# Convolution, attention and top-two mixture of experts over eight 56x56 images

A Trainium2 kernel in raw Bass, and a series of changes to it. Each change is traced through the code, then its result is given.

The kernel pipelines eight images of seven 448-token chunks through numbered bodies, and `LAG` says how many bodies each stage runs behind or ahead of attention. In the bodies sync issues the plain loads and stores, gpsimd scatters tokens into `sorted_x` and gathers expert results from `sorted_y`, and tensor, scalar and vector compute in 28 steps per body. `STEPS`, `EXPERT_STEPS`, `COMBINE_AT` and `COMBINED_AT` fix the step at which each of these three does a piece of work. `combines()` names the chunks whose two expert rows are weighted, added to the kept residual, transposed through `ps_y` and stored from `out_s`. Everything across engines is ordered by counted semaphores, most of which start at ONE.

## The inputs

The reference program's inputs, by name, type and shape:

~~~text
x: float32 [8, 64, 56, 56]
L0_conv_weight: float32 [64, 576]
L1_attn_Wq: float32 [64, 64]
L1_attn_bq: float32 [64]
L1_attn_Wk: float32 [64, 64]
L1_attn_bk: float32 [64]
L1_attn_Wv: float32 [64, 64]
L1_attn_bv: float32 [64]
L1_ffn_gate_w: float32 [64, 16]
L1_ffn_gate_b: float32 [16]
L1_ffn_w1: float32 [16, 64, 128]
L1_ffn_w2: float32 [16, 64, 128]
L1_ffn_w3: float32 [16, 128, 64]
~~~

## The kernel

This version passes the check below. Parts that the changes do not touch are left out, as marked.

~~~python
import concourse.bass as bass
from concourse import mybir
from contextlib import ExitStack
f32 = mybir.dt.float32
f32r = mybir.dt.float32r
i32 = mybir.dt.int32
u32 = mybir.dt.uint32
ALU = mybir.AluOpType
ACT = mybir.ActivationFunctionType
AX = mybir.AxisListType
BATCHES, CHANNELS, SIDE = 8, 64, 56
TOKENS = SIDE * SIDE
ROWS = 8
CHUNK = ROWS * SIDE
CHUNKS = TOKENS // CHUNK
ALL = BATCHES * CHUNKS
TILE = 112
PER = CHUNK // TILE
TILES = TOKENS // TILE
PAD = SIDE + 2
TAPS = 9
KERNEL = 3
EXPERTS, HIDDEN, TOP = 16, 128, 2
SLOTS = 128
SORTED_MOST = TOP * TOKENS // SLOTS + EXPERTS - 1
SLICE = -(-SORTED_MOST // CHUNKS)
PAIRS = SLICE // 2
SORTED_TILES = SLICE * CHUNKS
DIGIT = EXPERTS.bit_length() - 1
LAST_PAIRS = -(-(SORTED_MOST - SLICE * (CHUNKS - 1)) // 2)
ALL_PAIRS = PAIRS * (CHUNKS - 1) + LAST_PAIRS
FX_PARTS = ((0, 3), (3, PAIRS))
OCOLS = CHANNELS + 1
GN_EPS, LN_EPS = 1e-5, 1e-5
ONE = 1
ROWS_MOVED = 16 * TOP * PER
assert SLICE % 2 == 0 and TOKENS % CHUNK == 0 and 0 < LAST_PAIRS <= FX_PARTS[0][1]
LAG = {"pre": -CHUNKS, "post": 1, "experts": CHUNKS + 4}
SCATTERS = ((0,), (1, 2, 3), (4, 5, 6), (), (), (), ())
COMBINES = {5: (0, 1), 6: (2, 3), 7: (4, 5), 8: (6,)}
COMBINE_AT, COMBINED_AT = (11, 19, 22), (12, 21, 23)
LATE = ALL + 5
LAST = LATE + 2 * CHUNKS - 1
STEPS = [(2, "pre", "normed"),
         (4, "post", "attended"), (4, "post", "residual"), (4, "post", "norm2"), (4, "pre", "conv"), (4, "pre", "convolved"),
         (6, "held", "hold"), (7, "pre", "tokens"), (7, "post", "apply2"), (8, "post", "turned2"), (8, "pre", "norm1"),
         (10, "post", "gate"), (11, "post", "picked"), (12, "post", "gate_exp"), (12, "pre", "apply1"),
         (13, "post", "gates"), (14, "pre", "turned"), (21, "stats", "stats"),
         (22, "stats", "mean"), (23, "stats", "deviation"), (24, "stats", "variance"), (25, "stats", "scale")]
EXPERT_STEPS = sorted(
    (at + 5 * g, order, name, g) for g in range(PAIRS) for at, order, name in
    ((1, 1, "fx"), (3, 3, "hidden"), (3, 4, "gated"), (5, 0, "turn"), (7, 2, "down")))
NEXT_QUERIES = 0
KEYS = slice(1, CHANNELS)
MAX_FROM, MAX_TO = 2, 25
GROUP = 4
Z_AFTER = 2
PROBS = 6
SHIFT = 26
def wait_apart(engine, sem, value):
    engine.wait_ge(sem, value)
    engine.nop(nofuse=True)
def moved(count, parity):
    return (count + 1 - parity) // 2 * ROWS_MOVED
class Link:
    def __init__(self, engine, sem, start):
        self.engine, self.sem, self.start, self.count = engine, sem, start, 0
    def __call__(self, instruction, apart=False):
        instruction.then_inc(self.sem, 1)
        self.count += 1
        (wait_apart if apart else type(self.engine).wait_ge)(self.engine, self.sem, ONE + self.start + self.count)
class At:
    def __init__(self, u, c):
        self.u, self.c, self.static = u, c, isinstance(c, int)
        self.n = CHUNKS * u + c
        self.attends = 0 <= u < BATCHES
        self.ahead = self.attends and not (u == BATCHES - 1 and self.static and c == CHUNKS - 1)
        self.next_u = u + 1 if self.static and c == CHUNKS - 1 else u
        self.next_c = 0 if self.static and c == CHUNKS - 1 else c + 1
    def index(self, stage):
        return min(max(self.n - LAG[stage], 0), ALL)
    def active(self, stage):
        if stage == "held":
            return self.attends
        if stage == "stats":
            return 0 <= self.u + 2 < BATCHES
        return 0 <= self.n - LAG[stage] < ALL
    def scatters(self):
        return [CHUNKS * (self.u - 1) + c for c in SCATTERS[self.c]] if 0 <= self.u - 1 < BATCHES else []
    def combines(self):
        if self.n >= LATE:
            return [(2, ALL - 2 * CHUNKS + self.n - LATE)] if self.n <= LAST else []
        image, place = (self.u - 3, self.c + CHUNKS) if self.c < 2 else (self.u - 2, self.c)
        chunks = COMBINES[place] if place in COMBINES and 0 <= image < BATCHES - 2 else ()
        return [(slot + 2 - len(chunks), CHUNKS * image + c) for slot, c in enumerate(chunks)]
    def stores(self):
        if self.attends:
            return [self] if self.active("experts") else []
        ends = self.n == ALL + LAG["experts"] - 1
        return [At(*divmod(n, CHUNKS)) for n in range(self.n - 1, self.n + ends) if ALL <= n < ALL + LAG["experts"]]
    def combined_before(self):
        return sum(len(At(*divmod(n, CHUNKS)).combines()) for n in range(self.n))
    def batch(self, stage):
        return (self.n - LAG[stage]) // CHUNKS
    def pair_count(self):
        return LAST_PAIRS if self.static and self.chunk("experts") == CHUNKS - 1 else PAIRS
    def pairs_before(self):
        index = self.index("experts")
        return index // CHUNKS * ALL_PAIRS + index % CHUNKS * PAIRS
    def chunk(self, stage):
        return self.index(stage) - CHUNKS * self.batch(stage)
def alone_pairs():
    bodies = [At(*divmod(n, CHUNKS)) for n in range(ALL, ALL + LAG["experts"])]
    return [(at, pair) for at in bodies for pair in range(at.pair_count())]
def expert_steps(at):
    if at.attends:
# ... lines 117 to 127 left out
def iterations(engine, body):
    for n in range(-CHUNKS - 1, LAST + 1):
        body(At(*divmod(n, CHUNKS)))
def build(nc, x, conv_w, wq, bq, wk, bk, wv, bv, gate_w, gate_b, w1, w2, w3, out):
    def scratch(name, shape):
        return nc.dram_tensor(name, shape, f32, kind="Internal").ap()
# ... lines 134 to 139 left out
    with ctx:
        def sb(name, shape, dt=f32):
            return ctx.enter_context(nc.sbuf_tensor(name, shape, dt))
        def pb(name, shape, dt=f32):
            return ctx.enter_context(nc.psum_tensor(name, shape, dt))
# ... lines 145 to 238 left out
        ps_z = pb("ps_z", [128, 512])
        started = ctx.enter_context(nc.semaphore("started"))
        names = """weights_in w12_in w_twice wt_done wt_ready aug_link aug_ready qk_prod_done qk_hi_ready qk_ready consts pool_chain
            w12_link w12_ready image_in w3_in x_st_in stats_done gn_link gn_mean_ready gn_mean_done gn_dev_ready gn_var_done
            gn_var_ready gn_rstd_ready gn_scale_ready xh_in xg_ready border_ready
            conv_done xconv_ready tt_done tok_ready ln_link ln_var ln_rstd xn_link xn_ready xt_done
            q_done q_ready k_ready
            qa_ready max_done max_red maxneg_ready shiftT_done shift_ready s_done p_ready pv_done
            z_ready outp_done o_link o_used t_out_dma
            ln2_link r_var r_rstd xn2_link r_xn_ready r_t_done r_t_ready logit_done r_link gates_link logit_used gate_d_ready gate_e_ready
            gate_ready picks_ready total_done total_ready rank_done rank_ready rt_link slots_ready experts_ready
            held zeroed scattered0 scattered1 fx_a_in fx_b_in fx_t_done fxT_ready h_done th_ready f_link hid_ready ht_done
            ht_ready y_done fy_ready fy_out0 fy_out1 gathered0 gathered1 tc_in0 tc_in1 c_link c_ready c_t_done out_ready
            stored""".split()
        s = {n: ctx.enter_context(nc.semaphore(n)) for n in names}
        block = ctx.enter_context(nc.Block())
        def cols(c):
            return bass.ds(c * CHUNK, CHUNK)
        def tiles(c):
            return bass.ds(c * PER, PER)
        def wide(ap, shape):
            return ap.to_broadcast(shape)
        def halo(at, half):
            return slice(1 if at.c == 0 and half == 0 else 0, ROWS if at.c == CHUNKS - 1 and half == 1 else ROWS + 1)
        def edges(n):
            return n // CHUNKS * 2 + (1 if n % CHUNKS < CHUNKS - 1 else 2)
        @block.sync
        def _(sp):
            sp.wait_ge(started, 1)
            for half in range(2):
                for c in range(CHUNKS):
                    sp.dma_start(first_image[c][64 * half:64 * half + 64, :], x_v[0, :, c * CHUNK:(c + 1) * CHUNK])\
                        .then_inc(s["image_in"], 16)
            for half in range(2):
                sp.dma_start(raw_w[64 * half:64 * half + 64, :], conv_w).then_inc(s["weights_in"], 16)
            for m, w in enumerate((wq, wk, wv)):
                sp.dma_start(raw_a[:, m, :], w).then_inc(s["weights_in"], 16)
            for to, bias in ((wq_a[:, 0, 0:1], bq), (wk_a[:, 1, 0:1], bk), (wv_a[:, 0, 0:1], bv), (wv_a[:, 1, 0:1], bv)):
                sp.dma_start(to, bias.rearrange("(c a) -> c a", a=1)).then_inc(s["weights_in"], 16)
            sp.dma_start(gate_bb[:], gate_b.rearrange("(a c) -> a c", a=1).partition_broadcast(TILE)
                         .rearrange("p a c -> p (a c)")).then_inc(s["weights_in"], 16)
            for half in range(2):
                sp.dma_start(gate_s[64 * half:64 * half + 64, :], gate_w).then_inc(s["weights_in"], 16)
            def load_halo(b, c, count):
                wait_apart(sp, s["xconv_ready"], ONE + count)
                for half in range(2):
                    rows = halo(At(b - 1, c), half)
                    first = c * ROWS - 1 + half + rows.start
                    sp.dma_start(xh[64 * half:64 * half + 64, rows, :].rearrange("p h w -> p (h w)"),
                                 x_v[b, :, bass.ds(first * SIDE, (rows.stop - rows.start) * SIDE)])\
                        .then_inc(s["xh_in"], 16)
                for half in range(2):
                    sp.dma_start(x_now[64 * half:64 * half + 64, :],
                                 x_v[b, :, bass.ds(c * CHUNK + half * (CHUNK // 2), CHUNK // 2)]).then_inc(s["xh_in"], 16)
            def load_slice(at, part):
                nxt = At(at.next_u, at.next_c) if at.static else None
                active, b, c, count = (at.active("experts"), at.batch("experts"), at.chunk("experts") + 1, PAIRS) \
                    if nxt is None else \
                    (nxt.active("experts"), nxt.batch("experts"), nxt.chunk("experts"), nxt.pair_count())
                first, last = FX_PARTS[part]
                if active and first < count:
                    if part == 0:
                        for parity in range(2):
                            wait_apart(sp, s[f"scattered{parity}"], moved((b + 1) * CHUNKS, parity))
                    if at.active("experts"):
                        wait_apart(sp, s["fx_t_done"], ONE + at.pairs_before() + min(last, at.pair_count()))
                    last = min(last, count)
                    sp.dma_start(fx[:, 2 * first:2 * last, :, :].rearrange("p t a c -> p t (a c)"),
                                 sorted_x[b % 2][bass.ds((c * SLICE + 2 * first) * SLOTS, 2 * (last - first) * SLOTS)]
                                 .rearrange("(t p) c -> p t c", p=SLOTS)).then_inc((s["fx_a_in"], s["fx_b_in"])[part], 16)
            def store_out(k):
                wait_apart(sp, s["out_ready"], ONE + k + 1)
                sp.dma_start(out_v[k // CHUNKS, :, cols(k % CHUNKS)], out_s[:]).then_inc(s["stored"], 16)
            def body(at, following=None):
                if at.active("stats") and at.u > -2:
                    n = at.n + 2 * CHUNKS
                    wait_apart(sp, s["stats_done"], ONE + n)
                    for half in range(2):
                        sp.dma_start(x_st[64 * half:64 * half + 64, :], x_v[at.u + 2, :, cols(at.c)])\
                            .then_inc(s["x_st_in"], 16)
                for _, k in at.combines():
                    if k >= 1:
                        wait_apart(sp, s["c_ready"], ONE + k - 1)
                    sp.dma_start(tc[k % 2][:].rearrange("p a c -> p (a c)"),
                                 kept[bass.ds(k, 1)].rearrange("a p c -> (a p) c")).then_inc(s[f"tc_in{k % 2}"], 16)
                if at.u == -2:
                    sp.wait_ge(s["stats_done"], ONE + CHUNKS)
                    sp.dma_start(w3s[:], w3.rearrange("e h c -> h e c")).then_inc(s["w3_in"], 16)
                    load_halo(0, 0, 0)
                if at.u == -1:
                    for pair in [at.c, at.c + 1] if at.static and at.c == CHUNKS - 1 else [at.c]:
                        wait_apart(sp, s["w12_ready"], ONE + pair)
                        for half in range(2):
                            for m, w in enumerate((w1, w2)):
                                sp.dma_start((th, up)[m][64 * half:64 * half + 64],
                                             w[bass.ds(pair * 2, 2)].rearrange("e c h -> c e h")).then_inc(s["w12_in"], 16)
                if at.active("post"):
                    r = at.index("post")
                    wait_apart(sp, s["o_used"], ONE + r + 1)
                    sp.dma_start(kept[bass.ds(r, 1)].rearrange("a p c -> (a p) c"),
                                 t_now[:].rearrange("p a c -> p (a c)")).then_inc(s["t_out_dma"], 16)
                if at.active("pre") and following is not None:
                    b, c = following
                    load_halo(b, c, at.index("pre") + 1)
                load_slice(at, 0)
                for place, k in at.combines():
                    if place == 0:
                        store_out(k)
                load_slice(at, 1)
                for place, k in at.combines():
                    if place:
                        store_out(k)
                for mine in at.stores():
                    e, b, many = mine.index("experts"), mine.batch("experts"), 2 * mine.pair_count()
                    wait_apart(sp, s["fy_ready"], ONE + mine.pairs_before() + mine.pair_count())
                    if b >= 2:
                        for parity in range(2):
                            wait_apart(sp, s[f"gathered{parity}"], moved((b - 1) * CHUNKS, parity))
                    sp.dma_start(sorted_y[b % 2][bass.ds(mine.chunk("experts") * (SLICE * SLOTS), many * SLOTS)]
                                 .rearrange("(t p) c -> p t c", p=SLOTS), fy[e % 2][:, 0:many, :]).then_inc(s[f"fy_out{e % 2}"], 16)
            for n in range(-CHUNKS - 1, LAST + 1):
                at, nxt = [At(*divmod(m, CHUNKS)) for m in (n, n + 1)]
                body(at, (nxt.u + 1, nxt.c) if n >= -CHUNKS and nxt.u + 1 < BATCHES else None)
            sp.wait_ge(s["stored"], ONE + 16 * ALL)
        @block.gpsimd
        def _(pool):
            g = nc.gpsimd
            for n in names:
                if n not in ("zeroed", "scattered0", "scattered1", "gathered0", "gathered1"):
                    g.sem_inc(s[n], 1)
            g.sem_inc(started, 1)
            pool.wait_ge(started, 1)
            chain = Link(pool, s["pool_chain"], 0)
            chain(g.memset(ident[:], 0.0))
            chain(g.affine_select(out=ident[:], in_=ident[:], compare_op=ALU.not_equal, fill=1.0, base=0,
# ... lines 374 to 405 left out
            for p in range(2):
                for c in range(CHUNKS):
                    many = min(SLICE, 2 * ALL_PAIRS - c * SLICE)
                    for half in range(2):
                        g.dma_start(sorted_x[p][c * SLICE * SLOTS:(c * SLICE + many) * SLOTS, half * CHANNELS:(half + 1) * CHANNELS]
                                    .rearrange("(t p) c -> p t c", p=SLOTS), fy[0][:, 0:many, :])\
                            .then_inc(s["zeroed"], 16)
            pool.wait_ge(s["zeroed"], 4 * 16 * CHUNKS)
            def scatter(m):
                b, c = divmod(m, CHUNKS)
                wait_apart(pool, s["slots_ready"], ONE + b + 1)
                if m >= 2:
                    wait_apart(pool, s[f"scattered{m % 2}"], m // 2 * ROWS_MOVED)
                wait_apart(pool, s["r_xn_ready"], ONE + m + 1)
                if b >= 2:
                    wait_apart(pool, s["fx_a_in"], ONE + (b - 1) * CHUNKS * 16)
                    wait_apart(pool, s["fx_b_in"], ONE + (b - 1) * (CHUNKS - 1) * 16)
                for j in range(c * PER, (c + 1) * PER):
                    for k in range(TOP):
                        g.indirect_dma_start(
                            out=sorted_x[b % 2], out_offset=bass.IndirectOffsetOnAxis(ap=slot[:, b % 4, k, j:j + 1], axis=0),
                            in_=xn2[:, j, :, :].bitcast(f32).rearrange("p a c -> p (a c)"), in_offset=None).then_inc(s[f"scattered{m % 2}"], 16)
            def gather(k):
                b, c = divmod(k, CHUNKS)
                for parity in range(2):
                    wait_apart(pool, s[f"fy_out{parity}"], ONE + ((b + 1) * CHUNKS + 1 - parity) // 2 * 16)
                if k >= 1:
                    wait_apart(pool, s["c_ready"], ONE + k - 1)
                wait_apart(pool, s["slots_ready"], ONE + b + 1)
                for j in range(PER):
                    tile = c * PER + j
                    for m in range(TOP):
                        g.indirect_dma_start(
                            out=got[k % 2][m][:, j, :], out_offset=None, in_=sorted_y[b % 2],
                            in_offset=bass.IndirectOffsetOnAxis(ap=slot[:, b % 4, m, tile:tile + 1], axis=0)).then_inc(s[f"gathered{k % 2}"], 16)
            def norm1(at):
                wait_apart(pool, s["ln_var"], ONE + at.index("pre") + 1)
                g.tensor_tensor(ln_s[:, 3, :], ln_s[:, 2, :], minus_half[0:TILE, :], ALU.pow).then_inc(s["ln_rstd"], 1)
            def norm2(at):
                wait_apart(pool, s["r_var"], ONE + at.index("post") + 1)
                g.tensor_tensor(ln2_s[:, 3, :], ln2_s[:, 2, :], minus_half[0:TILE, :], ALU.pow).then_inc(s["r_rstd"], 1)
            def body(at):
                early = at.scatters() if at.c else []
                early = early[:1] if at.attends else early
                for m in early:
                    scatter(m)
                if at.active("post"):
                    norm2(at)
                if at.active("pre"):
                    norm1(at)
                for _, k in At(*divmod(at.n + 1, CHUNKS)).combines():
                    gather(k)
                for m in at.scatters()[len(early):]:
                    scatter(m)
                if at.active("stats") and at.static and at.c == CHUNKS - 1:
                    wait_apart(pool, s["gn_var_ready"], ONE + at.u + 3)
                    g.tensor_tensor(gn_rstd[:], gn_var[:], minus_half[:, 0:1], ALU.pow).then_inc(s["gn_rstd_ready"], 1)
            iterations(pool, body)
        @block.scalar
        def _(act):
            a = nc.scalar
            act.wait_ge(started, 1)
            def normed(at):
                n = at.index("pre")
                act.wait_ge(s["gn_scale_ready"], ONE + at.batch("pre") + 1)
                act.wait_ge(s["xh_in"], ONE + (n + 1) * 64)
                act.wait_ge(s["conv_done"], ONE + n)
                parts = [(slice(64 * half, 64 * half + 64), halo(at, half)) for half in range(2)] \
                    if at.c in (0, CHUNKS - 1) else [(slice(0, 128), slice(0, ROWS + 1))]
# ... lines 475 to 478 left out
            def hold(at):
                wait_apart(act, s["o_used"], ONE + at.n)
                a.activation(tok_held[:], tok[:, tiles(at.c), :], ACT.Copy).then_inc(s["held"], 1)
            def tokens(at):
                n = at.index("pre")
                if at.attends:
                    act.wait_ge(s["held"], ONE + at.n + 1)
                wait_apart(act, s["tt_done"], ONE + n + 1)
                a.activation(tok[:, tiles(at.c), :].rearrange("p (h j) c -> p h j c", h=2),
                             ps_y[0:TILE, 0:PER * CHANNELS].rearrange("p (j h c) -> p h j c", j=2, h=2), ACT.Copy)\
                    .then_inc(s["tok_ready"], 1)
            def turned(at):
                n = at.index("pre")
                act.wait_ge(s["xt_done"], ONE + n + 1)
                a.activation(k_a[at.batch("pre") % 2][:, cols(at.c)], ps_y[:, 0:CHUNK], ACT.Copy).then_inc(s["k_ready"], 1)
            def turned2(at):
                r = at.index("post")
                act.wait_ge(s["r_t_done"], ONE + r + 1)
                act.wait_ge(s["logit_done"], ONE + r)
                a.activation(xn2T[:], ps_y[:, 0:CHUNK], ACT.Copy).then_inc(s["r_t_ready"], 1)
            def gate_exp(at):
                r = at.index("post")
                act.wait_ge(s["gate_d_ready"], ONE + r + 1)
                act.wait_ge(s["gate_ready"], ONE + r)
                a.activation(gate_e[:], gate_d[:], ACT.Exp).then_inc(s["gate_e_ready"], 1)
            def combined(k):
                act.wait_ge(s["c_t_done"], ONE + k + 1)
                act.wait_ge(s["stored"], ONE + k * 16)
                a.activation(out_s[:], ps_y[0:CHANNELS, 0:CHUNK], ACT.Copy).then_inc(s["out_ready"], 1)
            def expert(at, name, pair):
                f = at.pairs_before() + pair
                if name == "fx":
                    act.wait_ge(s["fx_t_done"], ONE + f + 1)
                    act.wait_ge(s["h_done"], ONE + f)
                    a.activation(fxT[:], ps_z[:, 0:2 * SLOTS], ACT.Copy).then_inc(s["fxT_ready"], 1)
                elif name == "hidden":
                    act.wait_ge(s["h_done"], ONE + f + 1)
                    act.wait_ge(s["hid_ready"], ONE + f)
                    a.activation(th[:], (ps_x if at.attends else ps_s[f % 2])[:].rearrange("p (t m h) -> p t m h", t=2, m=2)[:, :, 0, :],
                                 ACT.Tanh, scale=0.5).then_inc(s["th_ready"], 1)
                elif name == "turn":
                    act.wait_ge(s["ht_done"], ONE + f + 1)
                    act.wait_ge(s["y_done"], ONE + f)
                    a.activation(hidT[:], (ps_z if at.attends else ps_m[0])[:, 0:2 * SLOTS], ACT.Copy).then_inc(s["ht_ready"], 1)
                elif name == "down":
                    act.wait_ge(s["y_done"], ONE + f + 1)
                    if pair == 0:
                        act.wait_ge(s[f"fy_out{at.index('experts') % 2}"], ONE + at.index("experts") // 2 * 16)
                    a.activation(fy[at.index("experts") % 2][:, 2 * pair:2 * pair + 2, :],
                                 (ps_x if at.attends else ps_m[1])[:, 0:2 * CHANNELS].rearrange("p (t c) -> p t c", c=CHANNELS),
                                 ACT.Copy, scale=0.5).then_inc(s["fy_ready"], 1)
            events = {"normed": normed, "hold": hold, "tokens": tokens, "turned": turned,
                      "turned2": turned2, "gate_exp": gate_exp}
            def next_queries(n):
                act.wait_ge(s["q_done"], ONE + n + 1)
                a.activation(q_a[:, bass.ds(n % 2, 1), :].rearrange("p a c -> p (a c)"), ps_y[:, 0:CHUNK], ACT.Copy)\
                    .then_inc(s["qa_ready"], 1)
            def next_shift(n):
                wait_apart(act, s["shiftT_done"], ONE + n + 1)
                a.activation(q_a[0:1, bass.ds(n % 2, 1), :].rearrange("p a c -> p (a c)"), ps_y[0:1, 0:CHUNK], ACT.Copy)\
                    .then_inc(s["shift_ready"], 1)
            def body(at):
                experts = expert_steps(at)
                for i in range(TILES):
                    if at.attends:
                        act.wait_ge(s["s_done"], ONE + at.n * TILES + (i + 1))
                        a.activation(prob[(at.n * TILES + i) % PROBS][:], ps_s[i % 2][0:TILE, 0:CHUNK], ACT.Exp).then_inc(s["p_ready"], 1)
                    if i == Z_AFTER and at.active("post"):
                        act.wait_ge(s["pv_done"], ONE + at.index("post") * TILES + TILES)
                        act.wait_ge(s["outp_done"], ONE + at.index("post"))
                        a.activation(z_s[:], ps_o[:, 0:CHUNK], ACT.Copy).then_inc(s["z_ready"], 1)
                    for step, stage, name in STEPS:
                        if step == i and name in events and at.active(stage):
                            events[name](at)
                    for place, k in at.combines():
                        if i == COMBINED_AT[place]:
                            combined(k)
                    for step, name, mine, pair in experts:
                        if step == i:
                            expert(mine, name, pair)
                    if i == NEXT_QUERIES and at.ahead:
                        next_queries(at.n + 1)
                    if i == SHIFT and at.ahead:
                        next_shift(at.n + 1)
                if at.u == -1 and at.static and at.c == CHUNKS - 1:
                    next_queries(0)
                    next_shift(0)
            iterations(act, body)
        @block.vector
        def _(dve):
# ... lines 569 to 610 left out
            def stats(at):
# ... lines 612 to 616 left out
                else:
                    dve.wait_ge(s["x_st_in"], ONE + (n - CHUNKS + 1) * 32)
                    v.bn_stats(gn_stats[:, bass.ds(at.c, 1), :].rearrange("p a b -> p (a b)"), x_st[:]).then_inc(s["stats_done"], 1)
                if not (at.static and at.c == CHUNKS - 1):
                    return
# ... lines 622 to 624 left out
            def last_of_image(event):
                return lambda at: event(at.u + 2) if at.static and at.c == CHUNKS - 1 else None
# ... lines 627 to 652 left out
            def norm1(at):
                n = at.index("pre")
                dve.wait_ge(s["tok_ready"], ONE + n + 1)
                layer_norm(Link(dve, s["ln_link"], n * 5), tok[:, tiles(at.c), :], "ln_var", ln_c, ln_s)
# ... lines 657 to 673 left out
            def reduces(n, which):
                for m in which:
                    dve.wait_ge(s["max_done"], ONE + n * TILES + (m + 1))
                    v.tensor_reduce(max_part[:, m % PER, m // PER:m // PER + 1],
                                    ps_m[m % 2][0:TILE, 0:CHUNK], AX.X, ALU.max).then_inc(s["max_red"], 1)
            def max_total(n):
                dve.wait_ge(s["max_red"], ONE + (n + 1) * TILES)
                dve.wait_ge(s["shiftT_done"], ONE + n)
                v.tensor_reduce(max_neg[:], max_part[:], AX.X, ALU.max, negate=True).then_inc(s["maxneg_ready"], 1)
            def attended(at):
                r = at.index("post")
# ... lines 685 to 696 left out
            def norm2(at):
                r = at.index("post")
                dve.wait_ge(s["o_used"], ONE + r + 1)
                layer_norm(Link(dve, s["ln2_link"], r * 5), t_now[:], "r_var", ln2_c, ln2_s)
# ... lines 701 to 741 left out
            def route_pick(b):
                dve.wait_ge(s["gate_ready"], ONE + (b + 1) * CHUNKS)
                v.tensor_tensor(picks[:], pick1[:], pick2[:], ALU.add).then_inc(s["picks_ready"], 1)
            def route_total(b, link):
                dve.wait_ge(s["total_done"], ONE + b + 1)
                v.tensor_copy(flat3(in_tile), ps_y[0:TILE, 0:EXPERTS * TILES]).then_inc(s["total_ready"], 1)
                dve.wait_ge(s["total_ready"], ONE + b + 1)
# ... lines 749 to 761 left out
            def route_start(b, link):
                link(v.tensor_tensor(upto[:], upto[:], run_start[:].unsqueeze(2).to_broadcast([TILE, EXPERTS, TILES]), ALU.add))
            def route_slot(b, link, m):
                link(v.tensor_tensor(picks[:], (pick1, pick2)[m][:], upto[:], ALU.mult))
                link(v.tensor_reduce(slot_f[:, m, :], picks[:].rearrange("p e t -> p t e"), AX.X, ALU.add))
            def route_slots(b, link):
                v.tensor_copy(slot[:, b % 4, :, :], slot_f[:]).then_inc(s["slots_ready"], 1)
                dve.wait_ge(s["slots_ready"], ONE + b + 1)
            def route_experts(b, link, part):
# ... lines 771 to 784 left out
            ROUTE = {15: route_total, 16: route_rank, 17: route_runs, 18: route_start, 19: lambda b, l: route_slot(b, l, 0),
# ... lines 786 to 788 left out
            def expert(at, name, pair):
                f = at.pairs_before() + pair
                if name == "gated":
                    dve.wait_ge(s["th_ready"], ONE + f + 1)
                    both = (ps_x if at.attends else ps_s[f % 2])[:].rearrange("p (t m h) -> p t m h", t=2, m=2)
                    v.scalar_tensor_tensor(out=up[:], in0=th[:], scalar=1.0, in1=both[:, :, 0, :],
                                           op0=ALU.add, op1=ALU.mult).then_inc(s["f_link"], 1)
                    dve.wait_ge(s["f_link"], ONE + f + 1)
                    dve.wait_ge(s["ht_done"], ONE + f)
                    v.tensor_tensor(hid[:], up[:], both[:, :, 1, :], ALU.mult).then_inc(s["hid_ready"], 1)
            def combine(k):
                b, c = divmod(k, CHUNKS)
                dve.wait_ge(s[f"gathered{k % 2}"], (k // 2 + 1) * ROWS_MOVED)
                dve.wait_ge(s[f"tc_in{k % 2}"], ONE + (k // 2 + 1) * 16)
                link = Link(dve, s["c_link"], k * 2)
                first, second = got[k % 2]
                for m in range(TOP):
                    last = v.tensor_tensor(got[k % 2][m][:], got[k % 2][m][:], gates[:, b % 4, m, tiles(c)].unsqueeze(2)
                                           .to_broadcast([TILE, PER, CHANNELS]), ALU.mult)
                link(last)
                link(v.tensor_tensor(first[:], first[:], second[:], ALU.add))
                dve.wait_ge(s["c_t_done"], ONE + k)
                v.tensor_tensor(t_out[:, :, 0:CHANNELS], tc[k % 2][:], first[:], ALU.add).then_inc(s["c_ready"], 1)
            events = {"normed": border, "convolved": conv, "norm1": norm1,
                      "apply1": apply1, "residual": attended, "norm2": norm2, "apply2": apply2, "picked": gate,
                      "gates": gates_of,
                      "stats": stats, "deviation": last_of_image(deviation), "scale": last_of_image(scale)}
            def body(at):
                routes = at.static and at.c == 0 and at.active("post")
                b = at.batch("post")
                done = 0
                link = Link(dve, s["rt_link"], b * 25)
                experts = expert_steps(at)
                for i in range(TILES):
                    if at.ahead:
                        reach = max_reach(i)
                        reduces(at.n + 1, range(done, reach))
                        done = reach
                    for step, stage, name in STEPS:
                        if step == i and name in events and at.active(stage):
                            events[name](at)
                    for place, k in at.combines():
                        if i == COMBINE_AT[place]:
                            combine(k)
                    for step, name, mine, pair in experts:
                        if step == i:
                            expert(mine, name, pair)
                    if i == 3 and at.u == -1:
                        expert_weights(at.c)
                    if routes and i == 14:
                        route_pick(b)
                    if routes and i in ROUTE:
                        ROUTE[i](b, link)
                    if i == NEXT_QUERIES and at.ahead:
                        next_queries(at.n + 1)
                    if i == MAX_TO and at.ahead:
                        max_total(at.n + 1)
                assert not routes or link.count == 25, link.count
                if at.u == -1 and at.static and at.c == CHUNKS - 1:
                    next_queries(0)
                    reduces(0, range(TILES))
                    max_total(0)
                    expert_weights(CHUNKS)
            iterations(dve, body)
        @block.tensor
        def _(pe):
# ... lines 855 to 911 left out
                def __init__(self):
                    self.readers = []
                def take(self, *readers):
                    for name, count in self.readers:
                        wait_apart(pe, s[name], ONE + count)
                    self.readers = list(readers)
# ... lines 918 to 975 left out
            def combined(k):
                bank_y.take(("out_ready", k + 1))
                wait_apart(pe, s["c_ready"], ONE + k + 1)
                for j in range(PER):
                    last = t.transpose(ps_y[:, j * TILE:(j + 1) * TILE], t_out[:, j, :], ident[0:TILE, 0:TILE])
                last.then_inc(s["c_t_done"], 1)
            def mean(at):
                if at.static and at.c == CHUNKS - 1:
                    b = at.u + 2
                    bank_y.take(("gn_var_ready", b + 1))
                    pe.wait_ge(s["gn_mean_ready"], ONE + b + 1)
                    t.matmul(ps_y[:, 0:1], pair_mean[:], gn_mv[:, 0:1], start=True, stop=True).then_inc(s["gn_mean_done"], 1)
# ... lines 988 to 993 left out
            def route_total(b):
                bank_y.take(("total_ready", b + 1))
                pe.wait_ge(s["picks_ready"], ONE + b + 1)
                t.matmul(ps_y[0:TILE, 0:EXPERTS * TILES], ones[:], flat_picks, start=True, stop=True).then_inc(s["total_done"], 1)
            def route_rank(b):
                bank_y.take(("rank_ready", b + 1))
                t.matmul(ps_y[0:TILE, 0:EXPERTS * TILES], before[:], flat_picks, start=True, stop=True).then_inc(s["rank_done"], 1)
            picked = {}
            def expert(at, name, pair):
                f = at.pairs_before() + pair
                if name == "fx":
                    if pair == FX_PARTS[0][0]:
                        pe.wait_ge(s["fx_a_in"], ONE + (at.index("experts") + 1) * 16)
                    if pair == FX_PARTS[1][0]:
                        pe.wait_ge(s["fx_b_in"], ONE + (at.batch("experts") * (CHUNKS - 1) + at.chunk("experts") + 1) * 16)
                    if pair == 0:
                        pe.wait_ge(s["w3_in"], ONE + 16)
                        pe.wait_ge(s["experts_ready"], ONE + at.batch("experts") + 1)
                    bank_z.take(("fxT_ready", f + 1))
                    for j in range(2):
# ... lines 1014 to 1039 left out
                elif name == "down":
                    (bank_x if at.attends else bank_down).take(("fy_ready", f + 1))
                    pe.wait_ge(s["ht_ready"], ONE + f + 1)
                    for j in range(2):
                        last = t.matmul((ps_x if at.attends else ps_m[1])[:, j * CHANNELS:(j + 1) * CHANNELS], hidT[:, j * SLOTS:(j + 1) * SLOTS],
                                        w3s[:, bass.ds(picked[2 * f + j], 1), :].rearrange("p a b -> p (a b)"),
                                        start=True, stop=True)
                    last.then_inc(s["y_done"], 1)
            events = {"conv": conv, "tokens": tokens, "turned": turned,
                      "attended": attended, "turned2": turned2, "gate": gate, "mean": mean,
                      "variance": variance}
            def body(at):
                pre, post = (at.index(n) for n in ("pre", "post"))
                if at.n <= ALL:
                    bank_x.readers = [("fy_ready", at.pairs_before())]
                    bank_z.readers = [("ht_ready", at.pairs_before()), ("xconv_ready", pre)]
                if at.n == ALL:
                    for bank in bank_h:
                        bank.readers = [("p_ready", ALL * TILES)]
                    for bank in (bank_turn, bank_down):
                        bank.readers = [("max_red", ALL * TILES)]
                bank_y.readers = [] if at.attends and at.c else \
                    [("k_ready", pre), ("logit_used", post), ("out_ready", at.combined_before()),
                     ("rank_ready", min(max(at.u - (at.c == 0), 0), BATCHES)),
                     ("gn_var_ready", min(max(at.u + 2, 0), BATCHES))]
                routes = at.static and at.c == 0 and at.active("post")
                done = 0
                experts = expert_steps(at)
                for i in range(TILES):
                    if at.attends:
                        scores(at, i)
                    reach = max_reach(i)
                    if at.ahead:
                        maxima(at.n + 1, at.next_u, range(done, min(done + 1, reach)))
                    first = i - 1 - GROUP
                    if i % GROUP == 1 and first >= 0 and at.attends:
                        weigh(at.n, at.u, first)
                    if i == 1 and at.active("post"):
                        weigh(at.index("post"), at.batch("post"), TILES - GROUP)
                    if at.ahead:
                        maxima(at.n + 1, at.next_u, range(min(done + 1, reach), reach))
                        done = reach
                    if i == NEXT_QUERIES and at.ahead:
                        queries(at.n + 1, at.next_u, at.next_c)
                    for step, stage, name in STEPS:
                        if step == i and name in events and at.active(stage):
                            events[name](at)
                    for place, k in at.combines():
                        if i == COMBINED_AT[place]:
                            combined(k)
                    for step, name, mine, pair in experts:
                        if step == i:
                            expert(mine, name, pair)
                    if i == SHIFT and at.ahead:
                        bank_y.take()
                        shift(at.n + 1)
                    if routes and i == 15:
                        route_total(at.batch("post"))
                    if routes and i == 16:
                        route_rank(at.batch("post"))
                if at.u == -1 and at.static and at.c == CHUNKS - 1:
                    queries(0, 0, 0)
                    maxima(0, 0, range(TILES))
                    bank_y.take()
                    shift(0)
            iterations(pe, body)
def max_reach(i):
    return min(TILES, max(0, -(-(i - MAX_FROM + 1) * TILES // (MAX_TO - MAX_FROM))))
INPUTS = ["x", "L0_conv_weight", "L1_attn_Wq", "L1_attn_bq", "L1_attn_Wk", "L1_attn_bk", "L1_attn_Wv", "L1_attn_bv",
          "L1_ffn_gate_w", "L1_ffn_gate_b", "L1_ffn_w1", "L1_ffn_w2", "L1_ffn_w3"]
def kernel(**inputs):
# ... lines 1111 to 1115 left out
    for name in INPUTS:
        a = np.ascontiguousarray(inputs[name])
        arrays[f"in_{name}"] = a
        args.append(nc.dram_tensor(f"in_{name}", a.shape, mybir.dt.from_np(a.dtype), kind="ExternalInput").ap())
    args.append(nc.dram_tensor("out_x", (BATCHES, CHANNELS, SIDE, SIDE), f32, kind="ExternalOutput").ap())
# ... lines 1121 to 1123 left out
~~~

## The check

Each version is built for the chip and then run in the instruction-level simulator with its race detector on. The run must end, and the outputs must be finite and agree with the reference within bounds. A version can fail by a data race (a PSUM bank conflict among them), a semaphore race, a deadlock, NaN or inf, wrong values, a read of memory that it has not written, or a refusal by the build. The simulator fills memory that was never written with NaN and refuses most reads of bytes that still belong to an earlier tile.

## Change 1, to the kernel above

~~~diff
--- before.py
+++ after.py
@@ -37,10 +37,9 @@
 assert SLICE % 2 == 0 and TOKENS % CHUNK == 0 and 0 < LAST_PAIRS <= FX_PARTS[0][1]
 LAG = {"pre": -CHUNKS, "post": 1, "experts": CHUNKS + 4}
 SCATTERS = ((0,), (1, 2, 3), (4, 5, 6), (), (), (), ())
-COMBINES = {5: (0, 1), 6: (2, 3), 7: (4, 5), 8: (6,)}
-COMBINE_AT, COMBINED_AT = (11, 19, 22), (12, 21, 23)
-LATE = ALL + 5
-LAST = LATE + 2 * CHUNKS - 1
+COMBINES = {4: (0, 1), 5: (2, 3), 6: (4, 5), 7: (6,)}
+COMBINE_AT, COMBINED_AT = (11, 19), (12, 21)
+LAST = ALL + 2 * CHUNKS
 STEPS = [(2, "pre", "normed"),
          (4, "post", "attended"), (4, "post", "residual"), (4, "post", "norm2"), (4, "pre", "conv"), (4, "pre", "convolved"),
          (6, "held", "hold"), (7, "pre", "tokens"), (7, "post", "apply2"), (8, "post", "turned2"), (8, "pre", "norm1"),
@@ -88,11 +87,9 @@
     def scatters(self):
         return [CHUNKS * (self.u - 1) + c for c in SCATTERS[self.c]] if 0 <= self.u - 1 < BATCHES else []
     def combines(self):
-        if self.n >= LATE:
-            return [(2, ALL - 2 * CHUNKS + self.n - LATE)] if self.n <= LAST else []
-        image, place = (self.u - 3, self.c + CHUNKS) if self.c < 2 else (self.u - 2, self.c)
-        chunks = COMBINES[place] if place in COMBINES and 0 <= image < BATCHES - 2 else ()
-        return [(slot + 2 - len(chunks), CHUNKS * image + c) for slot, c in enumerate(chunks)]
+        image, place = (self.u - 3, 7) if self.c == 0 else (self.u - 2, self.c)
+        chunks = COMBINES[place] if place in COMBINES and 0 <= image < BATCHES else ()
+        return [(slot + len(COMBINE_AT) - len(chunks), CHUNKS * image + c) for slot, c in enumerate(chunks)]
     def stores(self):
         if self.attends:
             return [self] if self.active("experts") else []
@@ -341,13 +338,9 @@
                     b, c = following
                     load_halo(b, c, at.index("pre") + 1)
                 load_slice(at, 0)
-                for place, k in at.combines():
-                    if place == 0:
-                        store_out(k)
                 load_slice(at, 1)
-                for place, k in at.combines():
-                    if place:
-                        store_out(k)
+                for _, k in at.combines():
+                    store_out(k)
                 for mine in at.stores():
                     e, b, many = mine.index("experts"), mine.batch("experts"), 2 * mine.pair_count()
                     wait_apart(sp, s["fy_ready"], ONE + mine.pairs_before() + mine.pair_count())
@@ -453,7 +446,7 @@
                     norm2(at)
                 if at.active("pre"):
                     norm1(at)
-                for _, k in At(*divmod(at.n + 1, CHUNKS)).combines():
+                for _, k in at.combines():
                     gather(k)
                 for m in at.scatters()[len(early):]:
                     scatter(m)
~~~

The change starts each image's combines one body earlier, drops the separate `LATE` schedule, groups the `store_out` calls after both `load_slice` calls, and gathers in the combining body. Two things are to be checked: whether the new `COMBINES` and `LAST` cover every chunk once and in order, and whether sync issues every `sorted_y` store that `gather(k)` awaits before it waits in `store_out(k)`.

`COMBINES` gives chunks 0 and 1 to place 4, 2 and 3 to 5, 4 and 5 to 6, and 6 to 7. Image b reaches these in bodies 7b + 18 to 7b + 21, so all 56 chunks come once and in order, the last in body 70 = `LAST`.

Slice 7b + 6 belongs to body 7b + 17. While `at.attends` holds, sync stores it there; from body 56 on, `range(self.n - 1, self.n + ends)` stores a slice a body later, save slice 55, which body 66 stores itself. Slice 48, of body 59, is therefore stored at the end of sync's body 60, which combines chunk 42. `gather(42)` asks `fy_out0` for ONE + 25 * 16 = 401, and even slices 0 to 46 give 385.

Vector's `combine(42)` then lacks `gathered0` at 22 * 128, and tensor stops at step 12 for `c_ready` ONE + 43. Sync's store stands behind `load_slice(at, 1)`, which asks `fx_t_done` for ONE + 224 + 5, and behind `store_out(42)`. Tensor, stopped, adds no more `fx` transposes and no chunk 42. Gather waits for sync, sync for tensor, tensor for vector, vector for gather.

Verdict: it deadlocks.

Result: the version deadlocked.

~~~text
DeadlockException: Deadlock detected!
simulate(): machine quiescent with 5 timeline(s) still parked — deadlock:
  Core 0: PE waits for DVE, DVE waits for PL, PL waits for SP, SP waits for PE.
  Core 0: PE is stuck at I-53294 (EventSemaphore, just before kernel.py:973): c_ready (Sem202) is 43 and must be >= 44. DVE I-24038 (TensorTensor, kernel.py:804) would add 1, but comes 5 instructions after I-24031, where DVE is stuck; 13 more instructions would add to it.
  Core 0: DVE is stuck at I-24031 (EventSemaphore, just before kernel.py:799): gathered0 (Sem197) is 2688 and must be >= 2816. PL I-5801 (DMACopy, kernel.py:431) would add 16, but comes 5 instructions after I-5792, where PL is stuck; 55 more instructions would add to it.
[cut]
~~~

## Change 2, to the kernel above

This one passes the check and is taken as given; a later change starts from it.

~~~diff
--- before.py
+++ after.py
@@ -341,13 +341,9 @@
                     b, c = following
                     load_halo(b, c, at.index("pre") + 1)
                 load_slice(at, 0)
-                for place, k in at.combines():
-                    if place == 0:
-                        store_out(k)
                 load_slice(at, 1)
-                for place, k in at.combines():
-                    if place:
-                        store_out(k)
+                for _, k in at.combines():
+                    store_out(k)
                 for mine in at.stores():
                     e, b, many = mine.index("experts"), mine.batch("experts"), 2 * mine.pair_count()
                     wait_apart(sp, s["fy_ready"], ONE + mine.pairs_before() + mine.pair_count())
~~~

## Change 3, on top of change 2

~~~diff
--- before.py
+++ after.py
@@ -37,10 +37,9 @@
 assert SLICE % 2 == 0 and TOKENS % CHUNK == 0 and 0 < LAST_PAIRS <= FX_PARTS[0][1]
 LAG = {"pre": -CHUNKS, "post": 1, "experts": CHUNKS + 4}
 SCATTERS = ((0,), (1, 2, 3), (4, 5, 6), (), (), (), ())
-COMBINES = {5: (0, 1), 6: (2, 3), 7: (4, 5), 8: (6,)}
-COMBINE_AT, COMBINED_AT = (11, 19, 22), (12, 21, 23)
-LATE = ALL + 5
-LAST = LATE + 2 * CHUNKS - 1
+COMBINES = {4: (0, 1), 5: (2, 3), 6: (4, 5), 7: (6,)}
+COMBINE_AT, COMBINED_AT = (11, 19), (12, 21)
+LAST = ALL + 2 * CHUNKS
 STEPS = [(2, "pre", "normed"),
          (4, "post", "attended"), (4, "post", "residual"), (4, "post", "norm2"), (4, "pre", "conv"), (4, "pre", "convolved"),
          (6, "held", "hold"), (7, "pre", "tokens"), (7, "post", "apply2"), (8, "post", "turned2"), (8, "pre", "norm1"),
@@ -88,16 +87,9 @@
     def scatters(self):
         return [CHUNKS * (self.u - 1) + c for c in SCATTERS[self.c]] if 0 <= self.u - 1 < BATCHES else []
     def combines(self):
-        if self.n >= LATE:
-            return [(2, ALL - 2 * CHUNKS + self.n - LATE)] if self.n <= LAST else []
-        image, place = (self.u - 3, self.c + CHUNKS) if self.c < 2 else (self.u - 2, self.c)
-        chunks = COMBINES[place] if place in COMBINES and 0 <= image < BATCHES - 2 else ()
-        return [(slot + 2 - len(chunks), CHUNKS * image + c) for slot, c in enumerate(chunks)]
-    def stores(self):
-        if self.attends:
-            return [self] if self.active("experts") else []
-        ends = self.n == ALL + LAG["experts"] - 1
-        return [At(*divmod(n, CHUNKS)) for n in range(self.n - 1, self.n + ends) if ALL <= n < ALL + LAG["experts"]]
+        image, place = (self.u - 3, 7) if self.c == 0 else (self.u - 2, self.c)
+        chunks = COMBINES[place] if place in COMBINES and 0 <= image < BATCHES else ()
+        return [(slot + len(COMBINE_AT) - len(chunks), CHUNKS * image + c) for slot, c in enumerate(chunks)]
     def combined_before(self):
         return sum(len(At(*divmod(n, CHUNKS)).combines()) for n in range(self.n))
     def batch(self, stage):
@@ -248,7 +240,7 @@
             ln2_link r_var r_rstd xn2_link r_xn_ready r_t_done r_t_ready logit_done r_link gates_link logit_used gate_d_ready gate_e_ready
             gate_ready picks_ready total_done total_ready rank_done rank_ready rt_link slots_ready experts_ready
             held zeroed scattered0 scattered1 fx_a_in fx_b_in fx_t_done fxT_ready h_done th_ready f_link hid_ready ht_done
-            ht_ready y_done fy_ready fy_out0 fy_out1 gathered0 gathered1 tc_in0 tc_in1 c_link c_ready c_t_done out_ready
+            ht_ready y_done fy_ready fy_out gathered0 gathered1 tc_in c_link c_ready c_t_done out_ready
             stored""".split()
         s = {n: ctx.enter_context(nc.semaphore(n)) for n in names}
         block = ctx.enter_context(nc.Block())
@@ -320,7 +312,7 @@
                     if k >= 1:
                         wait_apart(sp, s["c_ready"], ONE + k - 1)
                     sp.dma_start(tc[k % 2][:].rearrange("p a c -> p (a c)"),
-                                 kept[bass.ds(k, 1)].rearrange("a p c -> (a p) c")).then_inc(s[f"tc_in{k % 2}"], 16)
+                                 kept[bass.ds(k, 1)].rearrange("a p c -> (a p) c")).then_inc(s["tc_in"], 16)
                 if at.u == -2:
                     sp.wait_ge(s["stats_done"], ONE + CHUNKS)
                     sp.dma_start(w3s[:], w3.rearrange("e h c -> h e c")).then_inc(s["w3_in"], 16)
@@ -344,14 +336,14 @@
                 load_slice(at, 1)
                 for _, k in at.combines():
                     store_out(k)
-                for mine in at.stores():
-                    e, b, many = mine.index("experts"), mine.batch("experts"), 2 * mine.pair_count()
-                    wait_apart(sp, s["fy_ready"], ONE + mine.pairs_before() + mine.pair_count())
-                    if b >= 2:
+                if at.active("experts"):
+                    many = 2 * at.pair_count()
+                    wait_apart(sp, s["fy_ready"], ONE + at.pairs_before() + at.pair_count())
+                    if at.batch("experts") >= 2:
                         for parity in range(2):
-                            wait_apart(sp, s[f"gathered{parity}"], moved((b - 1) * CHUNKS, parity))
-                    sp.dma_start(sorted_y[b % 2][bass.ds(mine.chunk("experts") * (SLICE * SLOTS), many * SLOTS)]
-                                 .rearrange("(t p) c -> p t c", p=SLOTS), fy[e % 2][:, 0:many, :]).then_inc(s[f"fy_out{e % 2}"], 16)
+                            wait_apart(sp, s[f"gathered{parity}"], moved((at.batch("experts") - 1) * CHUNKS, parity))
+                    sp.dma_start(sorted_y[at.batch("experts") % 2][bass.ds(at.chunk("experts") * (SLICE * SLOTS), many * SLOTS)]
+                                 .rearrange("(t p) c -> p t c", p=SLOTS), fy[at.index("experts") % 2][:, 0:many, :]).then_inc(s["fy_out"], 16)
             for n in range(-CHUNKS - 1, LAST + 1):
                 at, nxt = [At(*divmod(m, CHUNKS)) for m in (n, n + 1)]
                 body(at, (nxt.u + 1, nxt.c) if n >= -CHUNKS and nxt.u + 1 < BATCHES else None)
@@ -423,8 +415,7 @@
                             in_=xn2[:, j, :, :].bitcast(f32).rearrange("p a c -> p (a c)"), in_offset=None).then_inc(s[f"scattered{m % 2}"], 16)
             def gather(k):
                 b, c = divmod(k, CHUNKS)
-                for parity in range(2):
-                    wait_apart(pool, s[f"fy_out{parity}"], ONE + ((b + 1) * CHUNKS + 1 - parity) // 2 * 16)
+                wait_apart(pool, s["fy_out"], ONE + (b + 1) * CHUNKS * 16)
                 if k >= 1:
                     wait_apart(pool, s["c_ready"], ONE + k - 1)
                 wait_apart(pool, s["slots_ready"], ONE + b + 1)
@@ -519,7 +510,7 @@
                 elif name == "down":
                     act.wait_ge(s["y_done"], ONE + f + 1)
                     if pair == 0:
-                        act.wait_ge(s[f"fy_out{at.index('experts') % 2}"], ONE + at.index("experts") // 2 * 16)
+                        act.wait_ge(s["fy_out"], ONE + max(at.index("experts") - 1, 0) * 16)
                     a.activation(fy[at.index("experts") % 2][:, 2 * pair:2 * pair + 2, :],
                                  (ps_x if at.attends else ps_m[1])[:, 0:2 * CHANNELS].rearrange("p (t c) -> p t c", c=CHANNELS),
                                  ACT.Copy, scale=0.5).then_inc(s["fy_ready"], 1)
@@ -795,7 +786,7 @@
             def combine(k):
                 b, c = divmod(k, CHUNKS)
                 dve.wait_ge(s[f"gathered{k % 2}"], (k // 2 + 1) * ROWS_MOVED)
-                dve.wait_ge(s[f"tc_in{k % 2}"], ONE + (k // 2 + 1) * 16)
+                dve.wait_ge(s["tc_in"], ONE + (k + 1) * 16)
                 link = Link(dve, s["c_link"], k * 2)
                 first, second = got[k % 2]
                 for m in range(TOP):
~~~

The change adopts an earlier combine schedule without `LATE`, stores each `fy` slice in its own body, and merges the paired semaphores into `fy_out` and `tc_in`. Two things are to be checked: whether each `fy_out` wait in `down` and `gather` is met only once the stores it names have landed, and whether each `tc_in` wait in `combine` is met only once `tc[k % 2]` is loaded.

`down` for slice e asks `fy_out` for ONE + (e - 1) * 16, which means stores 0 to e - 2. Store e - 2 leaves at the end of sync's body e + 9, ahead of the load of slice e in body e + 10, and tensor awaits that load's `fx_a_in` first. Both transfers span 128 partitions on 16 engines. The Trainium skill's DMA page says an engine's semaphore increment lands after its earlier writes, so store e - 2 is counted by then. `gather(7b)` needs store 7b + 6; store 7b + 7 stands behind `store_out(7b)`, which needs that gather. `fy_out` holds.

In body 18 `combines()` returns chunks 0 and 1, and sync issues both `tc` loads in a row. The guard for chunk 1 asks `c_ready` for ONE + 0, met since `g.sem_inc(s[n], 1)`. Both loads are in flight on `tc_in`, taking it from 1 to 33, while `combine(0)` asks for 17. The same page warns that two such transfers fill each other's count. Some of the 16 increments may be chunk 1's, so vector may read `tc[0]` before it has landed.

Verdict: it fails with a semaphore race.

Result: the version failed with a semaphore race.

~~~text
SemaphoreRace: DVE (I-17075) waits for semaphore $198 tc_in >= 17, which can be met by SP (I-534) (incremented it to 17) and also by SP (I-537) (incremented it to 33): on hardware the wait may pass after either.
~~~

## Change 4, to the kernel above

~~~diff
--- before.py
+++ after.py
@@ -89,7 +89,7 @@
         return [CHUNKS * (self.u - 1) + c for c in SCATTERS[self.c]] if 0 <= self.u - 1 < BATCHES else []
     def combines(self):
         if self.n >= LATE:
-            return [(2, ALL - 2 * CHUNKS + self.n - LATE)] if self.n <= LAST else []
+            return [(2, ALL - 2 * CHUNKS + self.n - LATE)]
         image, place = (self.u - 3, self.c + CHUNKS) if self.c < 2 else (self.u - 2, self.c)
         chunks = COMBINES[place] if place in COMBINES and 0 <= image < BATCHES - 2 else ()
         return [(slot + 2 - len(chunks), CHUNKS * image + c) for slot, c in enumerate(chunks)]
@@ -453,7 +453,7 @@
                     norm2(at)
                 if at.active("pre"):
                     norm1(at)
-                for _, k in At(*divmod(at.n + 1, CHUNKS)).combines():
+                for _, k in at.combines():
                     gather(k)
                 for m in at.scatters()[len(early):]:
                     scatter(m)
~~~

The change removes the `LAST` condition from `combines()` and makes gpsimd gather a chunk in the body that combines it instead of one body earlier. Two things are to be checked: whether every caller of `combines()` receives only chunks below `ALL`, and whether the `fy_out` stores that `gather(k)` awaits are issued on sync before sync waits in `store_out(k)`.

From `LATE` = 61 on, `combines()` yields chunk n - 19. Every engine, gpsimd included, now asks for no body past its own, and the loops stop at body 74, so the highest chunk is 55. `combined_before()` sums bodies below its own, at most 73, and sees no chunk beyond that range.

For images 0 to 5, slice 7b + 6 is stored at the end of sync's body 7b + 17, and `gather(7b)` runs in body 7b + 19. Slice 48 is stored in body 60 and `gather(42)` runs in body 61; slice 55 is stored in body 66 and `gather(49)` runs in body 68. Each store therefore precedes `store_out(k)` on sync. The gather's `c_ready` wait, ONE + k - 1, covers chunks up to k - 2, all combined in earlier bodies. `norm2` and `norm1`, ahead of it on gpsimd, need vector's steps 4 and 8, before `COMBINE_AT` 11. An early `scatter` there waits only on earlier bodies and earlier scatters.

In return, image b's first store awaits the gathers of image b - 2. The last of them is in body 7b + 8, before that store's body, 7b + 11 or later. No wait points forward.

Verdict: it passes the check.

Result: the version passed the check.

## Change 5, on top of change 4

~~~diff
--- before.py
+++ after.py
@@ -88,11 +88,9 @@
     def scatters(self):
         return [CHUNKS * (self.u - 1) + c for c in SCATTERS[self.c]] if 0 <= self.u - 1 < BATCHES else []
     def combines(self):
-        if self.n >= LATE:
-            return [(2, ALL - 2 * CHUNKS + self.n - LATE)]
-        image, place = (self.u - 3, self.c + CHUNKS) if self.c < 2 else (self.u - 2, self.c)
-        chunks = COMBINES[place] if place in COMBINES and 0 <= image < BATCHES - 2 else ()
-        return [(slot + 2 - len(chunks), CHUNKS * image + c) for slot, c in enumerate(chunks)]
+        image, place = (self.u - 3, 7) if self.c == 0 else (self.u - 2, self.c)
+        chunks = COMBINES[place] if place in COMBINES and 0 <= image < BATCHES else ()
+        return [(slot + len(COMBINE_AT) - len(chunks), CHUNKS * image + c) for slot, c in enumerate(chunks)]
     def stores(self):
         if self.attends:
             return [self] if self.active("experts") else []
~~~

The change rewrites `combines()` to use one rule for all images, mapping `c == 0` to place 7 and dropping the `LATE` branch, with `COMBINES`, `COMBINE_AT` and `LAST` unchanged. Two things are to be checked: whether every key of `COMBINES` is reached so that each image's seven chunks are returned, and whether the waits counted by `k` on `gathered0`, `gathered1`, `c_ready` and `stored` are reachable.

`COMBINES` has keys 5 to 8, while `combines()` produces places 1 to 7. Key 8 is never reached, so each image loses its chunk 6. Counts by `k` then fall short: chunk 7, first due in body 26, asks `stored` for ONE + 7 * 16 after six stores. That fault is real, but body 20 comes earlier.

`COMBINE_AT` has three entries, so `slot + len(COMBINE_AT) - len(chunks)` puts a pair at places 1 and 2, whose `COMBINED_AT` steps are 21 and 23. Body 20 (u = 2, c = 6) combines chunks 2 and 3. At step 22 tensor's `mean` for image 4 leaves `("gn_var_ready", 5)` on `bank_y`. At step 23 `combined(3)` takes the bank and waits for that count, which announces `gn_var`. `STEPS` puts `variance` at 24 and `scale` at 25.

Scalar at step 23 waits in `combined(3)` for `c_t_done` ONE + 4, ahead of `hidden` for pair 42 + 4. Vector's `gated` for that pair, also step 23, waits for `th_ready` ONE + 47. Tensor waits for vector, vector for scalar, scalar for tensor.

Verdict: it deadlocks.

Result: the version deadlocked.

~~~text
DeadlockException: Deadlock detected!
simulate(): machine quiescent with 6 timeline(s) still parked — deadlock:
  Core 0: DVE waits for ACT, ACT waits for PE, PE waits for DVE.
  Core 0: DVE is stuck at I-17299 (TensorScalarPtr, kernel.py:792): th_ready (Sem188) is 47 and must be >= 48. ACT I-8270 (Activation, kernel.py:515) would add 1, but comes 3 instructions after I-8266, where ACT is stuck; 209 more instructions would add to it.
  Core 0: ACT is stuck at I-8266 (EventSemaphore, just before kernel.py:505): c_t_done (Sem203) is 4 and must be >= 5. PE I-32615 (Matmult, kernel.py:978) would add 1, but comes 5 instructions after I-32609, where PE is stuck; 44 more instructions would add to it.
[cut]
~~~
